# A change to a kernel

A Trainium2 kernel in raw Bass. Each change is traced through the code before it is run; then its result is given, and at the end why.

## The inputs

The reference program's inputs, by name, type and shape:

~~~text
x: float32 [32, 128, 2048]
cond_128: float32 [32, 128]
fside_S_0: float32 [128]
L0_cond_weight: float32 [128, 32, 9]
L0_cond_c_weight: float32 [128, 128]
L1_cond_W0: float32 [128, 128]
L1_cond_b0: float32 [128]
L1_cond_W1: float32 [128, 128]
L1_cond_b1: float32 [128]
L1_cond_W2: float32 [128, 8]
L1_cond_b2: float32 [8]
L1_cond_weight: float32 [8, 128, 128, 1]
L1_cond_bias_k: float32 [8, 128]
L2_cond_W0: float32 [128, 128]
L2_cond_b0: float32 [128]
L2_cond_W1: float32 [128, 128]
L2_cond_b1: float32 [128]
L2_cond_W2: float32 [128, 8]
L2_cond_b2: float32 [8]
L2_cond_weight: float32 [8, 128, 128, 1]
L2_cond_bias_k: float32 [8, 128]
L3_cond_weight: float32 [128, 32, 9]
L3_cond_c_weight: float32 [128, 128]
~~~

## The kernel

This version passes the check below. Parts that the changes do not touch are left out, as marked.

~~~python
from contextlib import ExitStack
import concourse.bass as bass
from concourse import mybir
F32 = mybir.dt.float32
F32R = mybir.dt.float32r
ALU = mybir.AluOpType
ACT = mybir.ActivationFunctionType
AX = mybir.AxisListType
N, C, L = 32, 128, 2048
G = 4
GC = C // G
TAPS, PAD = 9, 4
PH = C // GC
S = L // PH
BLK = 64
ROWS = S // BLK
ROW = (ROWS + 2) * BLK
PLAIN = 1
SHIFTS = TAPS + PH - 1
TURNS = 3 * SHIFTS
ORDER = [*range(PH, 2 * PH), *range(PH), *range(2 * PH, SHIFTS)]
K = 8
D = 128
DMA = 16
RELAY = G * DMA
SQ = 32
RUNS = 4
FINE = 5
ATT = 2 * K
BIAS = 2 * G + 1
MIXED = K + 1
SAMPLES = N // G
PLANED = 2
def conditioned_residual_kernel(nc, x, cond, side, conv0_w, ctx0_w, mix1, mix2, conv3_w, ctx3_w, out):
    ctx = ExitStack()
    with ctx:
        def sb(name, shape, dt=F32):
            return ctx.enter_context(nc.sbuf_tensor(name, shape, dt))
        def sem(name):
            return ctx.enter_context(nc.semaphore(name))
        x_in = [sb(f"x_in{i}", [C, L]) for i in range(2)]
        x_planes = sb("x_planes", [C, PH, S])
        x_hi = [sb(f"x_hi{i}", [C, PH, ROW], F32R) for i in range(2)]
        x_lo = [sb(f"x_lo{i}", [C, PH, ROW], F32R) for i in range(2)]
        y_hi = sb("y_hi", [C, G, S], F32R)
        y_lo = sb("y_lo", [C, G, S], F32R)
        z_hi = sb("z_hi", [C, PH, ROW], F32R)
        z_lo = sb("z_lo", [C, PH, ROW], F32R)
        out_taps = sb("out_taps", [C, G, S])
        out_planes = sb("out_planes", [C, PH, S])
        out_sb = [sb(f"out_sb{i}", [C, L]) for i in range(2)]
        taps_hi = [sb(f"taps_hi{l}", [C, SHIFTS, C], F32R) for l in range(2)]
        taps_lo = [sb(f"taps_lo{l}", [C, SHIFTS, C], F32R) for l in range(2)]
        mix1_w = sb("mix1_w", [C, K, C])
# ... lines 55 to 76 left out
        taps_raw = [sb(f"taps_raw{l}", [C, TAPS, GC]) for l in range(2)]
# ... lines 78 to 104 left out
        ps = ctx.enter_context(nc.psum_tensor("ps", [C, 8, 512], F32))
# ... lines 106 to 150 left out
        agg_psum = sem("agg_psum")
        agg_done = sem("agg_done")
        mixed_psum = sem("mixed_psum")
        mixed_step = sem("mixed_step")
        mix2T_psum = sem("mix2T_psum")
        mix2T_done = sem("mix2T_done")
        halo_done = sem("halo_done")
        x0_halves = [sem(f"x0_half{h}") for h in range(2)]
        x_loaded = [sem(f"x_loaded{i}") for i in range(2)]
        x1_planed = sem("x1_planed")
        x_planed = sem("x_planed")
        x_hi_done = sem("x_hi_done")
        x_hi_edged = sem("x_hi_edged")
        x_lo_edged = sem("x_lo_edged")
        x_lo_done = sem("x_lo_done")
        conv0_done = sem("conv0_done")
        y_hi_done = sem("y_hi_done")
        y_lo_done = sem("y_lo_done")
        mats_step = sem("mats_step")
        mats_hi_done = sem("mats_hi_done")
        mats_lo_done = sem("mats_lo_done")
        prod_done = sem("prod_done")
        prod_summed = sem("prod_summed")
        prod_hi_done = sem("prod_hi_done")
        prod_lo_done = sem("prod_lo_done")
# ... lines 176 to 184 left out
        plain_ends = sem("plain_ends")
        far_zeroed = sem("far_zeroed")
        conv3_done = sem("conv3_done")
        out_act = sem("out_act")
        out_dve = sem("out_dve")
# ... lines 190 to 199 left out
        block = ctx.enter_context(nc.Block())
        def wait(eng, s, value):
            if not isinstance(value, int) or value > 0:
                eng.wait_ge(s, value)
        class Step:
            def __init__(self, half, parity):
                self.half, self.parity, self.i = half, parity, 2 * half + parity
            def has(self, d):
                return not isinstance(self.half, int) or 0 <= self.i + d < N
            def at(self, i):
                return isinstance(self.half, int) and self.i == i
            def par(self, d):
                return (self.parity + d) % 2
            def pair(self, d):
                return self.half + (self.parity + d) // 2
        LOOP = (2, (N - 4) // 2)
        ALL = [Step(i // 2, i % 2) for i in range(N + 1)]
        def bank(t, d):
            return G * t.par(d)
        def fine(t, d):
            return t.has(d) and not (isinstance(t.half, int) and t.i + d < FINE)
        def prod_at(t, d):
            if t.at(-d):
                return ps[:, 6:7, 384:512]
            if t.at(1 - d):
                return ps[:, 0:1, 0:C]
            return ps[:, bank(t, d - 1):bank(t, d - 1) + G, 0:2 * C if fine(t, d) else C]
        def planes(buf, s):
            return buf[:, PH * s.start:PH * s.stop].rearrange("c (s p) -> c p s", p=PH)
        def half(h):
            return slice(h * S // 2, (h + 1) * S // 2)
        def rows_half(buf, h):
            return buf.rearrange("c p (a b) -> c p a b", a=ROWS)[:, :, :, h * BLK // 2:(h + 1) * BLK // 2]
        def x_half(buf, h):
            return buf[:, h * L // 2:(h + 1) * L // 2].rearrange("c (b a p) -> c p a b", p=PH, a=ROWS)
        def plain(t, d):
            return isinstance(t.half, int) and (t.i + d < PLAIN or t.i + d == N - 1)
        def home(t, d):
            return slice(1, S + 1) if plain(t, d) else slice(BLK, BLK + S)
        def edges(buf):
            v = buf[:, :, :].rearrange("c p (a b) -> c p a b", b=BLK)
            return ((v[:, :, 0, 1:BLK], v[:, :, ROWS, 0:BLK - 1]), (v[:, :, ROWS + 1, 0:BLK - 1], v[:, :, 1, 1:BLK]))
        def x_order(t, d, buf):
            return buf.rearrange("c (s p) -> c p s", p=PH) if plain(t, d) else \
                buf.rearrange("c (b a p) -> c p a b", p=PH, a=ROWS)
        def row_order(t, d, buf):
            return buf if plain(t, d) else buf.rearrange("c p (a b) -> c p a b", a=ROWS)
        z_last = (x_hi[0], x_lo[0])
        def z_home(t, d):
            return z_last if t.at(N - 1 - d) else (z_hi, z_lo)
        HALF = S // 2
        last_taps = x_in[0][:, 0:4 * HALF].rearrange("c (h g s) -> c h g s", h=2, g=2)
        last_mid = x_in[1][:, :].rearrange("c (h g s) -> c h g s", h=2, g=G)
        last_out = x_planes[:, :, :].rearrange("c p s -> c (p s)").rearrange("c (h g s) -> c h g s", h=2, g=G)
        def blocks(mid):
            return mid.rearrange("c (p o b) -> c b o p", p=PH, o=SQ // PH)
        def columns_of(mid):
            return mid.rearrange("c (p r j) -> c j p r", p=PH, r=SQ)
        def positions(run):
            return run.rearrange("c (j s p) -> c j p s", s=SQ, p=PH)
        def last_bank(h):
            return G * (1 - h)
        def phase_columns(w, l, p):
            view = w[l][:, p:p + TAPS, :]
            return view[:, :, GC * p:GC * p + GC] if l == 0 else view[:, :, p:C:PH]
        def rows(r):
            return slice(GC * r, GC * r + GC)
        def first_part(p, h):
            return mix_w[0][rows(p), :, h, :].bitcast(F32), prod[:, h, :].bitcast(F32)
        def spreads(t, d):
            return RELAY * (t.pair(d) + t.par(d))
        @block.sync
        def _(sp):
            def load_x(t, d):
                b = t.i + d
                if isinstance(b, int) and b - 2 < PLANED:
                    wait(sp, x_lo_done, b - 1)
                else:
                    sp.wait_ge(x_planed, b - 1 - PLANED)
                sp.dma_start(x_in[t.par(d)][:, :], x[b]).then_inc(x_loaded[t.par(d)], DMA)
            def relay_out(t, d, phases=range(PH)):
                b = t.i + d
                sp.wait_ge(out_act, 2 * (b + 1))
                sp.wait_ge(out_dve, 2 * (b + 1))
                wait(sp, out_woven, b)
                for p in phases:
                    sp.dma_start(out_planes[:, p, :], out_taps[p:C:PH, :, :]).then_inc(out_relaid, DMA)
            def store(t, d):
                b = t.i + d
                sp.wait_ge(out_woven, b + 1)
                sp.dma_start(out[b].rearrange("(g o) x -> o g x", g=G), out_sb[t.par(d)][:, :]).then_inc(out_stored[t.par(d)], DMA)
            def spread_first():
                sp.wait_ge(prod_hi_done, 1)
                for p in range(2):
                    sp.dma_start(*first_part(p, 0)).then_inc(first_hi, DMA)
                sp.wait_ge(prod_lo_done, 1)
                for p in range(2):
                    sp.dma_start(*first_part(p, 1)).then_inc(first_lo, DMA)
            def spread_mix_w(t, d):
                b = t.i + d
                sp.wait_ge(prod_hi_done, b + 1)
                sp.wait_ge(prod_lo_done, b + 1)
                wait(sp, mix_done, PH * (b - 1))
                for p in range(PH):
                    sp.dma_start(mix_w[t.par(d)][rows(p), :, :, :].rearrange("o g h z -> o g (h z)").bitcast(F32),
                                 prod[:, :, :].rearrange("m h z -> m (h z)").bitcast(F32))\
                      .then_inc(mix_w_spread[t.par(d)], DMA)
            def one(t):
                if t.has(-2):
                    relay_out(t, -2)
                if t.has(3):
                    load_x(t, 3)
                if t.at(2):
                    spread_mix_w(t, 0)
                if t.has(-2):
                    store(t, -2)
                if t.has(1) and not t.at(1):
                    spread_mix_w(t, 1)
# ... lines 318 to 329 left out
            sp.dma_start(mix1_w[:, :, :], mix1[6].rearrange("k o i -> o k i")).then_inc(mix1_arrived, DMA)
            sp.dma_start(x_in[1][:, :], x[1]).then_inc(x_loaded[1], DMA)
            zero = Step(0, 0)
            spread_first()
# ... lines 334 to 339 left out
            def store_group(h, g):
                if g >= 2:
                    sp.wait_ge(last_runs[h], g + 1)
                else:
                    sp.wait_ge(last_biased[h], g + 1)
                sp.dma_start(out[N - 1, rows(g), h * L // 2:(h + 1) * L // 2].rearrange("o (i x) -> o i x", i=RUNS),
                             last_out[:, h, g, :]).then_inc(out_stored[1], DMA)
            store_group(0, 2)
            store_group(0, 3)
            store_group(0, 0)
            store_group(0, 1)
            for g in range(G - 1):
                store_group(1, g)
            sp.wait_ge(out_stored[0], DMA * (N // 2 - 1))
            sp.wait_ge(woven_stored, 2 * DMA)
            sp.wait_ge(out_stored[1], DMA * (N // 2 - 1 + 2 * G))
        @block.gpsimd
        def _(pool):
            def plane_x(t, d):
                b = t.i + d
                pool.wait_ge(x_loaded[t.par(d)], DMA * (t.pair(d) + t.par(d)))
                pool.wait_ge(x_lo_done, b)
                pool.wait_ge(x_hi_done, b)
                pool.tensor_copy(row_order(t, d, x_planes[:, :, :]), x_order(t, d, x_in[t.par(d)][:, :])).then_inc(x_planed, 1)
            def weave_out(t, d):
                b = t.i + d
                pool.wait_ge(out_relaid, RELAY * (b + 1))
                if b + 3 < N:
                    if fine(t, 1):
                        pool.wait_ge(mats_lo_done, 2 * (b + 3 - FINE + 1))
                    else:
                        pool.wait_ge(mats_step, 2 * K * (b + 4))
                wait(pool, out_stored[t.par(d)], DMA * t.pair(d))
                pool.tensor_copy(x_order(t, d, out_sb[t.par(d)][:, :]), row_order(t, d, out_planes[:, :, :]))\
                    .then_inc(out_woven, 1)
            def first_planes(t, d):
                pool.wait_ge(x_loaded[t.par(d)], DMA * (t.pair(d) + t.par(d)))
                pool.wait_ge(x_hi_done, 2)
                pool.wait_ge(x_lo_done, 2)
                for h in range(2):
                    if h == 0:
                        pool.wait_ge(z_hi_done, 1)
                    else:
                        pool.wait_ge(y_hi_done, G + 1)
                        pool.wait_ge(prod_lo_done, 2)
                    last = pool.tensor_copy(rows_half(x_planes[:, :, :], h), x_half(x_in[t.par(d)], h))
                last.then_inc(x_planed, 1)
            def one(t):
                if t.has(1):
                    plane_x(t, 1)
                if t.has(-2):
                    weave_out(t, -2)
            pool.memset(y_hi[:, 0, :].bitcast(F32), 0.0).then_inc(zeros_done, 1)
            pool.memset(ident[:, :], 0.0).then_inc(ident_step, 1)
            pool.wait_ge(ident_step, 1)
            pool.affine_select(out=ident[:, :], in_=ident[:, :], compare_op=ALU.not_equal, fill=1.0, base=0,
                               pattern=[[-1, C]], channel_multiplier=1).then_inc(ident_step, 1)
            pool.memset(ones[:, :], 1.0).then_inc(ident_step, 1)
            for w in (taps_hi[0], taps_lo[0]):
                pool.memset(w[:, 0:PH - 1, :].bitcast(F32), 0.0).then_inc(taps_zeroed[0], 1)
                pool.memset(w[:, TAPS:SHIFTS, :].bitcast(F32), 0.0).then_inc(taps_zeroed[0], 1)
            for buf in x_hi + x_lo + [z_hi, z_lo]:
                pool.memset(buf[:, :, 0:S + 2:S + 1].bitcast(F32), 0.0).then_inc(halo_done, 1)
            pool.memset(key_pair[:, K:2 * K], 0.0).then_inc(key_zeroed, 1)
            pool.memset(att_block, 0.0).then_inc(att_padded, 1)
# ... lines 405 to 407 left out
            for l, m in enumerate((mix1, mix2)):
                pool.dma_start(bias_k[K * l:K * l + K, :], m[7]).then_inc(bias_k_in, DMA)
            def spread_first():
                pool.wait_ge(prod_hi_done, 1)
                pool.dma_start(*first_part(PH - 1, 0)).then_inc(first_hi_pool, DMA)
                pool.wait_ge(prod_lo_done, 1)
                for p in range(2, PH):
                    pool.dma_start(*first_part(p, 1)).then_inc(first_lo_pool, DMA)
            def end_rows(i):
                pool.wait_ge(conv0_done, G * (i + 1))
                for buf in (x_hi[i % 2], x_lo[i % 2]):
                    pool.memset(buf[:, :, S + 1:S + 2].bitcast(F32), 0.0).then_inc(plain_ends, 1)
            def store_woven(h):
                pool.wait_ge(halves_woven, h + 1)
                pool.dma_start(out[N - 2, :, h * L // 2:(h + 1) * L // 2].rearrange("(g o) x -> o g x", g=G),
                               out_sb[0][:, h * L // 2:(h + 1) * L // 2]).then_inc(woven_stored, DMA)
            for buf in x_hi + x_lo + [z_hi, z_lo]:
                pool.memset(buf[:, :, ROW - 1:ROW].bitcast(F32), 0.0).then_inc(far_zeroed, 1)
            spread_first()
            first_planes(ALL[1], 1)
            for t in ALL[2:N]:
                if t.i >= N - 2:
                    end_rows(t.i - 1)
                one(t)
            store_woven(0)
            store_woven(1)
        HALOS = 6
        @block.scalar
        def _(act):
            def high_x(t, d):
                b, p = t.i + d, t.par(d)
                act.wait_ge(x_planed, b + 1 - PLANED)
                act.wait_ge(conv0_done, G * (b - 1))
                act.activation(x_hi[p][:, :, home(t, d)], x_planes[:, :, :], ACT.Copy).then_inc(x_hi_done, 1)
                if not plain(t, d):
                    act.wait_ge(x_hi_done, b + 1)
                    for o, i in edges(x_hi[p]):
                        last = act.activation(o, i.bitcast(F32), ACT.Copy)
                    last.then_inc(x_hi_edged, 1)
            def edges_low_x(t, d):
                b, p = t.i + d, t.par(d)
                act.wait_ge(x_lo_done, b + 1)
                for o, i in edges(x_lo[p]):
                    last = act.activation(o, i.bitcast(F32), ACT.Copy)
                last.then_inc(x_lo_edged, 1)
            def edges_z(t):
                for z, done in ((z_hi, z_hi_done), (z_lo, z_lo_done)):
                    act.wait_ge(done, 2 * (t.i + 1))
                    for o, i in edges(z):
                        last = act.activation(o, i.bitcast(F32), ACT.Copy)
                last.then_inc(z_edged, 1)
            def plane_x1(h):
                act.wait_ge(x_loaded[1], DMA)
                act.activation(rows_half(x_planes[:, :, :], h), x_half(x_in[1], h), ACT.Copy).then_inc(x1_planed, 1)
            def high_x1():
                act.wait_ge(x1_planed, 2)
                act.activation(x_hi[1][:, :, BLK:BLK + S], x_planes[:, :, :], ACT.Copy).then_inc(x_hi_done, 1)
                act.wait_ge(x_hi_done, 2)
                for o, i in edges(x_hi[1]):
                    last = act.activation(o, i.bitcast(F32), ACT.Copy)
                last.then_inc(x_hi_edged, 1)
            def high_y(t):
                b = t.i
                for g in range(G):
                    act.wait_ge(conv0_done, G * b + g + 1)
                    act.activation(y_hi[:, g, :], ps[:, bank(t, 0) + g, :], ACT.Identity,
                                   bias=bias_tab[:, b, g:g + 1]).then_inc(y_hi_done, 1)
            def high_z(t):
                b = t.i
                if t.at(0):
                    act.wait_ge(bias_tab_done, 3)
                for h in range(2):
                    act.wait_ge(mix_done, PH * b + 2 * h + 2)
                    k = bank(t, 0) + 2 * h
                    act.activation(z_home(t, 0)[0][:, 2 * h:2 * h + 2, home(t, 0)], ps[:, k:k + 2, :], ACT.Identity,
                                   bias=bias_tab[:, b, 2 * G:BIAS]).then_inc(z_hi_done, 1)
            def evac_out(t, d):
                b = t.i + d
                wait(act, out_relaid, RELAY * b)
                for g in range(2):
                    act.wait_ge(conv3_done, G * b + g + 1)
                    act.activation(out_taps[:, g, :], ps[:, bank(t, d) + g, :], ACT.Identity,
                                   bias=bias_tab[:, b, G + g:G + g + 1]).then_inc(out_act, 1)
            def taps_high(l, p):
                act.wait_ge(taps_zeroed[l], 4)
                act.wait_ge(taps_raw_step[l], 2)
                act.activation(phase_columns(taps_hi, l, p), taps_raw[l][:, :, :], ACT.Copy)\
                   .then_inc(taps_hi_done[l], 1)
            def spread_first():
                act.wait_ge(prod_hi_done, 1)
                act.dma_start(*first_part(2, 0)).then_inc(first_hi, DMA)
            def gelus(m):
                act.wait_ge(hidden_psum, m + 1)
                act.wait_ge(mlp_cols_done, 1)
                for l in range(2):
                    o, h = hid[l][m], ps[:, 6, 64 + 32 * (2 * m + l):96 + 32 * (2 * m + l)]
                    if m == 1:
                        o = o.rearrange("c (a n) -> c a n", a=G)
                        h = h.rearrange("c (a n) -> c a n", a=1).to_broadcast([C, G, N])
                    act.activation(o, h, ACT.Gelu, bias=mlp_b[l][m]).then_inc(hidden_done, 1)
            def mix2_transposed(h):
                act.wait_ge(mix2T_psum, h + 1)
                act.activation(mix2_wT[:, 4 * h:4 * h + 4, :].rearrange("i k o -> i (k o)"), ps[:, 4 + h, :],
                               ACT.Copy).then_inc(mix2T_done, 1)
            def high_mats(t, d):
                b = t.i + d
                act.wait_ge(prod_done, G * b)
                for n, (hi, mat) in enumerate(((mat1_hi[:, :], mat1), (mat2T_parts[:, 0, :], mat2T))):
                    act.wait_ge(mats_step, 2 * K * b + 2 * (K - 1) + n + 1)
                    act.activation(hi, mat[:, :], ACT.Copy).then_inc(mats_hi_done, 1)
            def one(t):
                if fine(t, 1):
                    high_mats(t, 1)
                if t.has(0):
                    high_y(t)
                if t.has(1):
                    high_x(t, 1)
                if t.at(N - 1):
                    high_z(t)
                    evac_out(t, -1)
                else:
                    evac_out(t, -1)
                    if t.at(1):
                        high_z(t)
                    if not plain(t, 1):
                        edges_low_x(t, 1)
                    if not t.at(1):
                        high_z(t)
                    if not plain(t, 0):
                        edges_z(t)
            def relay_last():
                act.wait_ge(out_act, 2 * (N - 1))
                act.wait_ge(out_dve, 2 * (N - 1))
                act.wait_ge(out_woven, N - 2)
                for p in range(2, PH):
                    act.dma_start(out_planes[:, p, :], out_taps[p:C:PH, :, :]).then_inc(out_relaid, DMA)
            def evac_last(h):
                for g in range(2, G):
                    act.wait_ge(last_conv_done[h], g + 1)
                    act.activation(last_taps[:, h, g - 2, :], ps[:, last_bank(h) + g, 0:HALF], ACT.Identity,
                                   bias=bias_tab[:, N - 1, G + g:G + g + 1]).then_inc(last_evac[h], 1)
            def bias_last():
                for g in range(2):
                    act.wait_ge(last_runs[1], g + 1)
                    o = last_out[:, 1, g, :]
                    act.activation(o, o, ACT.Identity, bias=bias_tab[:, N - 1, G + g:G + g + 1])\
                       .then_inc(last_biased[1], 1)
            def weave_half(h):
                if h == 0:
                    act.wait_ge(out_relaid, RELAY * (N - 1))
                    act.wait_ge(out_stored[0], DMA * (N // 2 - 1))
                act.activation(x_half(out_sb[0], h), rows_half(out_planes[:, :, :], h), ACT.Copy).then_inc(halves_woven, 1)
            def product_out(t, d):
                act.wait_ge(prod_lo_done, t.i + d)
                act.wait_ge(prod_done, G * (t.i + d + 1))
                act.activation(prod_sum[:, :], prod_at(t, d)[:, 0, :], ACT.Copy).then_inc(prod_summed, 1)
            act.dma_start(conv_in[0], conv0_w).then_inc(conv_w_in[0], DMA)
            act.dma_start(cond_in, cond).then_inc(cond_arrived, DMA)
# ... lines 566 to 578 left out
            for r in range(G):
                at = (GC + SAMPLES) * r
                act.activation(own_samples[rows(r), :], ident[rows(r), at:at + SAMPLES], ACT.Copy).then_inc(own_done, 1)
            act.wait_ge(condT_psum, 1)
            act.activation(condT, ps[:, 6, 0:N], ACT.Copy).then_inc(condT_done, 1)
            for p in range(PH):
                taps_high(0, p)
            act.wait_ge(mlp_cols_psum, 1)
            act.activation(mlp_col[:, N:N + 5], ps[:, 6, N:N + 5], ACT.Copy).then_inc(mlp_cols_done, 1)
            gelus(0)
            gelus(1)
# ... lines 590 to 595 left out
            for l in range(2):
                act.activation(ctxT[l], ps[:, 7, 128 * l:128 * l + 128], ACT.Copy).then_inc(ctxT_done, 1)
            mix2_transposed(0)
            mix2_transposed(1)
            act.wait_ge(agg_psum, 1)
            act.activation(agg[:, :], ps[:, 6, 320:320 + N], ACT.Copy).then_inc(agg_done, 1)
            plane_x1(0)
            plane_x1(1)
# ... lines 604 to 610 left out
            act.wait_ge(mixed_psum, 1)
            act.activation(bias_tab[:, 0:N, 2 * G], ps[:, 5, 0:N], ACT.Copy).then_inc(bias_tab_done, 1)
            act.wait_ge(bias_tab_done, 3)
            spread_first()
# ... lines 615 to 624 left out
            weave_half(0)
            weave_half(1)
            evac_last(1)
            bias_last()
            act.wait_ge(last_runs[1], G)
            act.dma_start(out[N - 1, rows(G - 1), L // 2:L].rearrange("o (i x) -> o i x", i=RUNS), last_out[:, 1, G - 1, :])\
               .then_inc(out_stored[1], DMA)
        @block.vector
        def _(dve):
            def low_x(t, d):
                b, p = t.i + d, t.par(d)
                dve.wait_ge(x_hi_done, b + 1)
                dve.tensor_tensor(out=x_lo[p][:, :, home(t, d)], in0=x_planes[:, :, :],
                                  in1=x_hi[p][:, :, home(t, d)].bitcast(F32), op=ALU.subtract).then_inc(x_lo_done, 1)
            def low_direct(b, s, p, done=False):
                last = dve.tensor_tensor(out=x_lo[b][:, p, 1 + s.start:1 + s.stop], in0=planes(x_in[b], s)[:, p, :],
                                         in1=x_hi[b][:, p, 1 + s.start:1 + s.stop].bitcast(F32), op=ALU.subtract)
                if done:
                    last.then_inc(x_lo_done, 1)
            def low_y(t):
                b = t.i
                for g in range(G):
                    dve.wait_ge(y_hi_done, G * b + g + 1)
                    dve.scalar_tensor_tensor(out=y_lo[:, g, :], in0=ps[:, bank(t, 0) + g, :],
                                             scalar=bias_tab[:, b, g:g + 1],
                                             in1=y_hi[:, g, :].bitcast(F32), op0=ALU.add, op1=ALU.subtract)\
                       .then_inc(y_lo_done, 1)
# ... lines 652 to 660 left out
            def evac_out(t, d):
                b = t.i + d
                wait(dve, out_relaid, RELAY * b)
                for g in range(2, G):
                    dve.wait_ge(conv3_done, G * b + g + 1)
                    dve.tensor_scalar(out_taps[:, g, :], ps[:, bank(t, d) + g, :],
                                      bias_tab[:, b, G + g:G + g + 1], None, ALU.add).then_inc(out_dve, 1)
            def mix_matrices(t, d, steps=range(K)):
                b = t.i + d
                wait(dve, prod_done, G * b)
                for k in steps:
                    if t.at(-d):
# ... lines 673 to 684 left out
            def low_mats(t, d):
                b = t.i + d
                for n, (lo, hi, mat) in enumerate(((mat1_lo[:, :], mat1_hi[:, :], mat1),
                                                    (mat2T_parts[:, 1, :], mat2T_parts[:, 0, :], mat2T))):
                    dve.wait_ge(mats_step, 2 * K * b + 2 * (K - 1) + n + 1)
                    dve.wait_ge(mats_hi_done, 2 * (b - FINE) + n + 1)
                    dve.tensor_tensor(out=lo, in0=mat[:, :], in1=hi.bitcast(F32), op=ALU.subtract)\
                       .then_inc(mats_lo_done, 1)
            def split_product(t, d):
# ... lines 694 to 700 left out
                elif not t.at(-d):
                    dve.wait_ge(mix_w_spread[t.par(d - 1)], spreads(t, d - 1))
                if not t.at(1 - d):
                    dve.tensor_reduce(out=prod_sum[:, :], in_=prod_at(t, d).rearrange("m r (h z) -> m z h r", z=C), axis=AX.XY,
# ... lines 705 to 711 left out
            def turn_taps(l):
                dve.wait_ge(conv_w_in[l], DMA)
                dve.transpose(taps_raw[l][:, :, :], conv_in[l].rearrange("o c t -> o t c")).then_inc(taps_raw_step[l], 1)
                dve.wait_ge(fold_done, 1)
                dve.wait_ge(taps_raw_step[l], 1)
                dve.tensor_tensor(out=taps_raw[l][:, PAD, :], in0=taps_raw[l][:, PAD, :], in1=fold[:, :], op=ALU.add)\
                   .then_inc(taps_raw_step[l], 1)
            def taps_low(l, p):
                dve.wait_ge(taps_hi_done[l], p + 1)
                dve.tensor_tensor(out=phase_columns(taps_lo, l, p), in0=taps_raw[l][:, :, :],
                                  in1=phase_columns(taps_hi, l, p).bitcast(F32), op=ALU.subtract)\
                   .then_inc(taps_lo_done[l], 1)
            def one(t):
                if t.has(1):
                    mix_matrices(t, 1)
                if fine(t, 1):
                    low_mats(t, 1)
                if t.has(0):
                    low_y(t)
                if t.has(1):
                    split_product(t, 1)
                if t.has(1) and not t.at(2):
                    low_x(t, 1)
                if t.at(N - 1):
                    low_z(t)
                    evac_out(t, -1)
                else:
                    evac_out(t, -1)
                    if t.at(2):
                        low_x(t, 1)
                    low_z(t)
# ... lines 743 to 755 left out
            def bias_first_half():
                for g in range(2):
                    dve.wait_ge(last_runs[0], g + 1)
                    o = last_out[:, 0, g, :]
                    dve.tensor_scalar(o, o, bias_tab[:, N - 1, G + g:G + g + 1], None, ALU.add)\
                       .then_inc(last_biased[0], 1)
            def second(t):
                low_y(t)
                mix_matrices(t, 1)
                evac_out(t, -1)
                low_x(t, 1)
                low_z(t)
                split_product(t, 1)
            def ctx_columns(l):
                dve.scalar_tensor_tensor(
                    out=ctx_cols[l],
                    in0=ps[:, 7, 256 + N * l:256 + N * l + N].rearrange("c (a n) -> c a n", a=1).to_broadcast([C, G, N]),
                    scalar=side_col,
                    in1=of_group[:, :].rearrange("c (g a) -> c g a", a=1).to_broadcast([C, G, N]),
                    op0=ALU.add, op1=ALU.mult).then_inc(ctx_cols_done, 1)
# ... lines 776 to 786 left out
            for h in range(2):
                dve.wait_ge(x0_halves[h], DMA)
                last = dve.tensor_copy(x_hi[0][:, :, 1 + half(h).start:1 + half(h).stop], planes(x_in[0], half(h)))
            last.then_inc(x_hi_done, 1)
            dve.wait_ge(taps_zeroed[0], 4)
            for p in range(PH):
                taps_low(0, p)
            turn_taps(1)
            dve.wait_ge(x_hi_done, 1)
            low_direct(0, half(0), slice(0, 1))
            low_direct(0, half(1), slice(0, 1))
            dve.wait_ge(logits_psum, 1)
            for l in range(2):
                dve.tensor_reduce(out=att_max[l], in_=ps[:, 6, 192 + K * l:192 + K * l + K], axis=AX.X, op=ALU.max,
                                  negate=True).then_inc(max_done, 1)
            low_direct(0, half(0), slice(1, 2))
            dve.wait_ge(exp_done, 2)
# ... lines 804 to 852 left out
        @block.tensor
        def _(pe):
            def conv_turns(first_bank, l, hi, lo, done, turns, step):
                for n in turns:
                    k, d = n // SHIFTS, ORDER[n % SHIFTS]
                    w, a = ((taps_hi[l], hi), (taps_lo[l], hi), (taps_hi[l], lo))[k]
                    c = step * (d // PH)
                    for g in range(G):
                        tile = pe.matmul(ps[:, first_bank + g, :], w[rows(g), d, :],
                                         a[rows(g), d % PH, c:c + S], start=(n == 0), stop=(n == TURNS - 1))
                        if n == TURNS - 1:
                            tile.then_inc(done, 1)
            def conv0(t, turns=range(TURNS)):
                b = t.i
                if turns[0] == 0:
                    pe.wait_ge(x_hi_done, b + 1)
                    if t.at(N - 1):
                        pe.wait_ge(plain_ends, 2)
                    wait(pe, out_act, 2 * (b - 1))
                    wait(pe, out_dve, 2 * (b - 1))
                for low in (False, True):
                    part = [n for n in turns if (n >= 2 * SHIFTS) == low]
                    if low and part and part[0] == 2 * SHIFTS:
                        pe.wait_ge(x_lo_done, b + 1)
                    inside = part if plain(t, 0) else [n for n in part if n % (2 * SHIFTS) < PH]
                    across = [n for n in part if n not in inside]
                    x = (x_hi[t.par(0)], x_lo[t.par(0)])
                    conv_turns(bank(t, 0), 0, *x, conv0_done, inside, 1 if plain(t, 0) else BLK)
                    if across:
                        if t.at(PLAIN):
                            pe.wait_ge(far_zeroed, HALOS)
                        pe.wait_ge(x_lo_edged if low else x_hi_edged, b + 1 - PLAIN)
                        conv_turns(bank(t, 0), 0, *x, conv0_done, across, BLK)
            def conv3(t, d, turns=range(TURNS)):
                b = t.i + d
                if turns[0] == 0:
                    pe.wait_ge(z_lo_done, 2 * (b + 1))
                    if not plain(t, d):
                        if t.at(PLAIN - d):
                            pe.wait_ge(far_zeroed, HALOS)
                        pe.wait_ge(z_edged, b + 1 - PLAIN)
                    if t.at(1):
                        pe.wait_ge(taps_hi_done[1], PH)
                    if t.at(1) or t.at(2):
                        pe.wait_ge(prod_summed, b + 2)
                conv_turns(bank(t, d), 1, z_hi, z_lo, conv3_done, turns, 1 if plain(t, d) else BLK)
            def last_conv(h):
                if h == 0:
                    pe.wait_ge(z_lo_done, 2 * N)
                    pe.wait_ge(plain_ends, 4)
                else:
                    pe.wait_ge(out_act, 2 * (N - 1))
                    pe.wait_ge(out_dve, 2 * (N - 1))
                for n in range(TURNS):
                    k, d = n // SHIFTS, n % SHIFTS
                    w, a = ((taps_hi[1], z_last[0]), (taps_lo[1], z_last[0]), (taps_hi[1], z_last[1]))[k]
                    s = d // PH + HALF * h
                    for g in range(G):
                        tile = pe.matmul(ps[:, last_bank(h) + g, 0:HALF], w[rows(g), d, :],
                                         a[rows(g), d % PH, s:s + HALF], start=(n == 0), stop=(n == TURNS - 1))
                        if n == TURNS - 1:
                            tile.then_inc(last_conv_done[h], 1)
            def product(t, d):
                b = t.i + d
                pe.wait_ge(mats_step, 2 * K * (b + 1))
                at = prod_at(t, d)
                if t.at(-d) or t.at(1 - d):
                    if t.at(1 - d):
                        pe.wait_ge(z_lo_done, 1)
                    pe.matmul(at[:, 0, :], mat1[:, :], mat2T[:, :], start=True, stop=True).then_inc(prod_done, G)
                elif not fine(t, d):
                    if t.at(2 - d):
                        pe.wait_ge(z_lo_done, 2 * b)
                    else:
                        pe.wait_ge(y_lo_done, G * b)
                    for r in range(G):
                        pe.matmul(at[:, r, :], mat1[rows(r), :], mat2T[rows(r), :], start=True, stop=True)\
                          .then_inc(prod_done, 1)
                else:
                    pe.wait_ge(mats_lo_done, 2 * (b - FINE + 1))
                    pe.wait_ge(y_lo_done, G * b)
                    for n, w in enumerate((mat1_hi, mat1_lo)):
                        for r in range(G):
                            part = pe.matmul(at[:, r, :], w[rows(r), :], mat2T_parts[rows(r), :, :].rearrange("m h z -> m (h z)"),
                                             start=(n == 0), stop=(n == 1))
                            if n == 1:
                                part.then_inc(prod_done, 1)
            def mix(t):
# ... lines 941 to 947 left out
                else:
                    pe.wait_ge(mix_w_spread[t.par(0)], spreads(t, 0))
                if t.has(1) and not (t.at(0) or t.at(1)):
                    pe.wait_ge(prod_summed, b + 2)
                for n, (g, h, a) in enumerate(terms):
                    if t.at(0) and n == 2 * G:
                        pe.wait_ge(first_lo, 2 * DMA)
                        pe.wait_ge(first_lo_pool, 2 * DMA)
                    for p in range(PH):
                        tile = pe.matmul(ps[:, bank(t, 0) + p, :], w[rows(p), g, h, :], a[rows(p), g, :],
                                         start=(n == 0), stop=(n == 3 * G - 1))
                        if n == 3 * G - 1:
                            tile.then_inc(mix_done, 1)
            MID = TURNS // 2
            LATER = 20
            def one(t):
                if t.at(2):
                    conv0(t, range(20))
                    product(t, 0)
                    conv0(t, range(20, TURNS))
                elif t.has(0) and not t.at(1):
                    conv0(t)
                if t.at(1):
                    conv3(t, -1, range(SHIFTS))
                    pe.wait_ge(taps_lo_done[1], PH)
                    conv3(t, -1, range(SHIFTS, TURNS))
                    mix(t)
                    return
                mid = MID + 4 if t.at(2) else MID if t.at(N - 1) else LATER
                if t.has(-1):
                    conv3(t, -1, range(mid))
                if t.has(1):
                    product(t, 1)
                if t.at(N - 1):
                    mix(t)
                if t.has(-1):
                    conv3(t, -1, range(mid, TURNS))
                if t.has(0) and not t.at(N - 1):
                    mix(t)
            def mix2_transposes(h):
                pe.wait_ge(mix2_arrived, DMA)
                pe.wait_ge(att_tab_done, 1)
                for k in range(4):
                    last = pe.transpose(ps[:, 4 + h, 128 * k:128 * k + 128], mix2_in[:, 4 * h + k, :], ident[:, :])
                last.then_inc(mix2T_psum, 1)
            def mixed_bias(k):
                if k == 0:
# ... lines 995 to 1000 left out
                if k == MIXED - 1:
                    last.then_inc(mixed_psum, 1)
            def contexts():
                pe.wait_ge(ctxT_done, 2)
                pe.wait_ge(att_tab_done, 1)
                for l in range(2):
                    last = pe.matmul(ps[:, 7, 256 + N * l:256 + N * l + N], ctxT[l], condT, start=True, stop=True)
                last.then_inc(ctx_psum, 1)
            def conv_biases():
                pe.wait_ge(ctx_cols_done, 2)
                pe.wait_ge(columns_done, 2)
                for l in range(2):
                    last = pe.matmul(ps[:, 7, 128 * l:128 * l + 128], columns[l],
                                     ctx_cols[l].rearrange("c g n -> c (g n)"), start=True, stop=True)
                last.then_inc(bias_psum, 1)
            def hidden(m):
                pe.wait_ge(hidden_w_in[m], 2 * DMA)
# ... lines 1018 to 1021 left out
                for l in range(2):
                    at = 64 + 32 * (2 * m + l)
                    last = pe.matmul(ps[:, 6, at:at + 32], mlp_w[l][m], condT if m == 0 else hid[l][0],
                                     start=True, stop=True)
                last.then_inc(hidden_psum, 1)
            def logits():
                pe.wait_ge(hidden_done, 4)
# ... lines 1029 to 1033 left out
                for l in range(2):
                    last = pe.matmul(o, hid[l][1], key_pair[:, K * l:K * l + ATT], start=False, stop=(l == 1))
                last.then_inc(logits_psum, 1)
            def spread_attention():
                pe.wait_ge(spread_done, 1)
                pe.wait_ge(ctxT_done, 2)
                for r in range(G):
                    pe.matmul(ps[:, G + r, 384:512], ones[rows(r), :], spread[rows(r), :, :].rearrange("n m k -> n (m k)"),
                              start=True, stop=True).then_inc(att_tab_psum, 1)
            def keep_busy(n, banks=range(G)):
                for i in range(n):
                    pe.matmul(ps[:, banks[i % len(banks)], :], y_hi[:, 0, 0:C], y_hi[:, 0, :], start=True, stop=True)
# ... lines 1046 to 1100 left out
_INS = ['x', 'cond_128', 'fside_S_0', 'L0_cond_weight', 'L0_cond_c_weight',
# ... lines 1102 to 1104 left out
def kernel(**inputs):
# ... lines 1106 to 1111 left out
    for name in _INS:
# ... lines 1113 to 1116 left out
        a[name] = nc.dram_tensor(f"in_{name}", v.shape, _mybir.dt.from_np(v.dtype), kind="ExternalInput").ap()
    out = nc.dram_tensor("out", (N, C, L), F32, kind="ExternalOutput").ap()
# ... lines 1119 to 1124 left out
~~~

## The check

Each version is built for the chip and then run in the instruction-level simulator with its race detector on. The run must end, and the outputs must be finite and agree with the reference within bounds. A version can fail by a data race, a semaphore race, a deadlock, NaN or inf, wrong values, a read of memory that it has not written, or a refusal by the build. The simulator fills memory that was never written with NaN and refuses most reads of bytes that still belong to an earlier tile.

## Change 1, to the kernel above

~~~diff
--- before.py
+++ after.py
@@ -19,6 +19,9 @@
 SHIFTS = TAPS + PH - 1
 TURNS = 3 * SHIFTS
 ORDER = [*range(PH, 2 * PH), *range(PH), *range(2 * PH, SHIFTS)]
+WHOLE = [*range(PH, 2 * PH), PH - 1, 2 * PH]
+PARTIAL = PH - 1
+FIRST_MIXED = 2
 K = 8
 D = 128
 DMA = 16
@@ -39,7 +42,7 @@
         def sem(name):
             return ctx.enter_context(nc.semaphore(name))
         x_in = [sb(f"x_in{i}", [C, L]) for i in range(2)]
-        x_planes = sb("x_planes", [C, PH, S])
+        x_full = [sb(f"x_full{i}", [C, PH, ROW]) for i in range(2)]
         x_hi = [sb(f"x_hi{i}", [C, PH, ROW], F32R) for i in range(2)]
         x_lo = [sb(f"x_lo{i}", [C, PH, ROW], F32R) for i in range(2)]
         y_hi = sb("y_hi", [C, G, S], F32R)
@@ -160,6 +163,7 @@
         x1_planed = sem("x1_planed")
         x_planed = sem("x_planed")
         x_hi_done = sem("x_hi_done")
+        x_full_edged = sem("x_full_edged")
         x_hi_edged = sem("x_hi_edged")
         x_lo_edged = sem("x_lo_edged")
         x_lo_done = sem("x_lo_done")
@@ -236,9 +240,16 @@
             return isinstance(t.half, int) and (t.i + d < PLAIN or t.i + d == N - 1)
         def home(t, d):
             return slice(1, S + 1) if plain(t, d) else slice(BLK, BLK + S)
-        def edges(buf):
+        def edges(buf, above=slice(0, PH), below=slice(0, PH)):
             v = buf[:, :, :].rearrange("c p (a b) -> c p a b", b=BLK)
-            return ((v[:, :, 0, 1:BLK], v[:, :, ROWS, 0:BLK - 1]), (v[:, :, ROWS + 1, 0:BLK - 1], v[:, :, 1, 1:BLK]))
+            return ((v[:, above, 0, 1:BLK], v[:, above, ROWS, 0:BLK - 1]),
+                    (v[:, below, ROWS + 1, 0:BLK - 1], v[:, below, 1, 1:BLK]))
+        def mixed(t, d):
+            return not isinstance(t.half, int) or t.i + d >= FIRST_MIXED
+        def split_edges(t, d, buf):
+            return edges(buf, slice(PH - 1, PH), slice(0, 1)) if mixed(t, d) else edges(buf)
+        def full_edges(buf):
+            return edges(buf, slice(0, PARTIAL), slice(1, PH))
         def x_order(t, d, buf):
             return buf.rearrange("c (s p) -> c p s", p=PH) if plain(t, d) else \
                 buf.rearrange("c (b a p) -> c p a b", p=PH, a=ROWS)
@@ -250,7 +261,7 @@
         HALF = S // 2
         last_taps = x_in[0][:, 0:4 * HALF].rearrange("c (h g s) -> c h g s", h=2, g=2)
         last_mid = x_in[1][:, :].rearrange("c (h g s) -> c h g s", h=2, g=G)
-        last_out = x_planes[:, :, :].rearrange("c p s -> c (p s)").rearrange("c (h g s) -> c h g s", h=2, g=G)
+        last_out = x_full[0][:, :, :].rearrange("c p s -> c (p s)")[:, 0:L].rearrange("c (h g s) -> c h g s", h=2, g=G)
         def blocks(mid):
             return mid.rearrange("c (p o b) -> c b o p", p=PH, o=SQ // PH)
         def columns_of(mid):
@@ -360,7 +371,14 @@
                 pool.wait_ge(x_loaded[t.par(d)], DMA * (t.pair(d) + t.par(d)))
                 pool.wait_ge(x_lo_done, b)
                 pool.wait_ge(x_hi_done, b)
-                pool.tensor_copy(row_order(t, d, x_planes[:, :, :]), x_order(t, d, x_in[t.par(d)][:, :])).then_inc(x_planed, 1)
+                pool.wait_ge(conv0_done, G * b)
+                x = x_full[t.par(d)]
+                pool.tensor_copy(row_order(t, d, x[:, :, home(t, d)]), x_order(t, d, x_in[t.par(d)][:, :])).then_inc(x_planed, 1)
+                if not plain(t, d):
+                    pool.wait_ge(x_planed, b + d + 1 - PLANED)
+                    for o, i in full_edges(x):
+                        last = pool.tensor_copy(o, i)
+                    last.then_inc(x_full_edged, 1)
             def weave_out(t, d):
                 b = t.i + d
                 pool.wait_ge(out_relaid, RELAY * (b + 1))
@@ -382,8 +400,12 @@
                     else:
                         pool.wait_ge(y_hi_done, G + 1)
                         pool.wait_ge(prod_lo_done, 2)
-                    last = pool.tensor_copy(rows_half(x_planes[:, :, :], h), x_half(x_in[t.par(d)], h))
+                    last = pool.tensor_copy(rows_half(x_full[t.par(d)][:, :, home(t, d)], h), x_half(x_in[t.par(d)], h))
                 last.then_inc(x_planed, 1)
+                pool.wait_ge(x_planed, 1)
+                for o, i in full_edges(x_full[t.par(d)]):
+                    last = pool.tensor_copy(o, i)
+                last.then_inc(x_full_edged, 1)
             def one(t):
                 if t.has(1):
                     plane_x(t, 1)
@@ -417,12 +439,16 @@
                 pool.wait_ge(conv0_done, G * (i + 1))
                 for buf in (x_hi[i % 2], x_lo[i % 2]):
                     pool.memset(buf[:, :, S + 1:S + 2].bitcast(F32), 0.0).then_inc(plain_ends, 1)
+                if i == N - 3:
+                    pool.memset(x_full[i % 2][:, :, S + 1:S + 2], 0.0).then_inc(plain_ends, 1)
             def store_woven(h):
                 pool.wait_ge(halves_woven, h + 1)
                 pool.dma_start(out[N - 2, :, h * L // 2:(h + 1) * L // 2].rearrange("(g o) x -> o g x", g=G),
                                out_sb[0][:, h * L // 2:(h + 1) * L // 2]).then_inc(woven_stored, DMA)
             for buf in x_hi + x_lo + [z_hi, z_lo]:
                 pool.memset(buf[:, :, ROW - 1:ROW].bitcast(F32), 0.0).then_inc(far_zeroed, 1)
+            for buf in x_full:
+                pool.memset(buf[:, :, 0:ROW:ROW - 1], 0.0).then_inc(far_zeroed, 1)
             spread_first()
             first_planes(ALL[1], 1)
             for t in ALL[2:N]:
@@ -432,22 +458,23 @@
             store_woven(0)
             store_woven(1)
         HALOS = 6
+        FAR = 8
         @block.scalar
         def _(act):
             def high_x(t, d):
                 b, p = t.i + d, t.par(d)
                 act.wait_ge(x_planed, b + 1 - PLANED)
                 act.wait_ge(conv0_done, G * (b - 1))
-                act.activation(x_hi[p][:, :, home(t, d)], x_planes[:, :, :], ACT.Copy).then_inc(x_hi_done, 1)
+                act.activation(x_hi[p][:, :, home(t, d)], x_full[p][:, :, home(t, d)], ACT.Copy).then_inc(x_hi_done, 1)
                 if not plain(t, d):
                     act.wait_ge(x_hi_done, b + 1)
-                    for o, i in edges(x_hi[p]):
+                    for o, i in split_edges(t, d, x_hi[p]):
                         last = act.activation(o, i.bitcast(F32), ACT.Copy)
                     last.then_inc(x_hi_edged, 1)
             def edges_low_x(t, d):
                 b, p = t.i + d, t.par(d)
                 act.wait_ge(x_lo_done, b + 1)
-                for o, i in edges(x_lo[p]):
+                for o, i in split_edges(t, d, x_lo[p]):
                     last = act.activation(o, i.bitcast(F32), ACT.Copy)
                 last.then_inc(x_lo_edged, 1)
             def edges_z(t):
@@ -458,10 +485,10 @@
                 last.then_inc(z_edged, 1)
             def plane_x1(h):
                 act.wait_ge(x_loaded[1], DMA)
-                act.activation(rows_half(x_planes[:, :, :], h), x_half(x_in[1], h), ACT.Copy).then_inc(x1_planed, 1)
+                act.activation(rows_half(x_full[1][:, :, BLK:BLK + S], h), x_half(x_in[1], h), ACT.Copy).then_inc(x1_planed, 1)
             def high_x1():
                 act.wait_ge(x1_planed, 2)
-                act.activation(x_hi[1][:, :, BLK:BLK + S], x_planes[:, :, :], ACT.Copy).then_inc(x_hi_done, 1)
+                act.activation(x_hi[1][:, :, BLK:BLK + S], x_full[1][:, :, BLK:BLK + S], ACT.Copy).then_inc(x_hi_done, 1)
                 act.wait_ge(x_hi_done, 2)
                 for o, i in edges(x_hi[1]):
                     last = act.activation(o, i.bitcast(F32), ACT.Copy)
@@ -634,7 +661,7 @@
             def low_x(t, d):
                 b, p = t.i + d, t.par(d)
                 dve.wait_ge(x_hi_done, b + 1)
-                dve.tensor_tensor(out=x_lo[p][:, :, home(t, d)], in0=x_planes[:, :, :],
+                dve.tensor_tensor(out=x_lo[p][:, :, home(t, d)], in0=x_full[p][:, :, home(t, d)],
                                   in1=x_hi[p][:, :, home(t, d)].bitcast(F32), op=ALU.subtract).then_inc(x_lo_done, 1)
             def low_direct(b, s, p, done=False):
                 last = dve.tensor_tensor(out=x_lo[b][:, p, 1 + s.start:1 + s.stop], in0=planes(x_in[b], s)[:, p, :],
@@ -862,12 +889,51 @@
                                          a[rows(g), d % PH, c:c + S], start=(n == 0), stop=(n == TURNS - 1))
                         if n == TURNS - 1:
                             tile.then_inc(done, 1)
+            def whole_turns(first_bank, l, hi, lo, turns, step, first):
+                for k, d in turns:
+                    w, a = ((taps_hi[l], hi), (taps_lo[l], hi), (taps_hi[l], lo))[k]
+                    c = step * (d // PH)
+                    for g in range(G):
+                        pe.matmul(ps[:, first_bank + g, :], w[rows(g), d, :], a[rows(g), d % PH, c:c + S],
+                                  start=(first and (k, d) == turns[0]), stop=False)
+            def partial_turns(first_bank, l, full, done, step):
+                for n in range(PARTIAL):
+                    for g in range(G):
+                        for p in range(PH):
+                            d = n if p <= n else n + TAPS
+                            c = step * (d // PH)
+                            tile = pe.matmul(ps[rows(p), first_bank + g, :], taps_raw[l][rows(g), d - p, :],
+                                             full[rows(g), d % PH, c:c + S], start=False, stop=(n == PARTIAL - 1))
+                        if n == PARTIAL - 1:
+                            tile.then_inc(done, 1)
+            def conv0_mixed(t, middle=None):
+                b = t.i
+                hi, lo, full = x_hi[t.par(0)], x_lo[t.par(0)], x_full[t.par(0)]
+                step = 1 if plain(t, 0) else BLK
+                near, far = WHOLE[:PH], WHOLE[PH:]
+                pe.wait_ge(x_hi_done, b + 1)
+                if t.at(N - 1):
+                    pe.wait_ge(plain_ends, 3)
+                wait(pe, out_act, 2 * (b - 1))
+                wait(pe, out_dve, 2 * (b - 1))
+                whole_turns(bank(t, 0), 0, hi, lo, [(k, d) for k in range(2) for d in near], step, True)
+                if not plain(t, 0):
+                    pe.wait_ge(x_hi_edged, b + 1 - PLAIN)
+                whole_turns(bank(t, 0), 0, hi, lo, [(k, d) for k in range(2) for d in far], step, False)
+                if not plain(t, 0):
+                    pe.wait_ge(x_full_edged, b + 1 - PLANED)
+                pe.wait_ge(x_lo_done, b + 1)
+                whole_turns(bank(t, 0), 0, hi, lo, [(2, d) for d in near], step, False)
+                if not plain(t, 0):
+                    pe.wait_ge(x_lo_edged, b + 1 - PLAIN)
+                whole_turns(bank(t, 0), 0, hi, lo, [(2, d) for d in far], step, False)
+                if middle:
+                    middle()
+                partial_turns(bank(t, 0), 0, full, conv0_done, step)
             def conv0(t, turns=range(TURNS)):
                 b = t.i
                 if turns[0] == 0:
                     pe.wait_ge(x_hi_done, b + 1)
-                    if t.at(N - 1):
-                        pe.wait_ge(plain_ends, 2)
                     wait(pe, out_act, 2 * (b - 1))
                     wait(pe, out_dve, 2 * (b - 1))
                 for low in (False, True):
@@ -880,7 +946,7 @@
                     conv_turns(bank(t, 0), 0, *x, conv0_done, inside, 1 if plain(t, 0) else BLK)
                     if across:
                         if t.at(PLAIN):
-                            pe.wait_ge(far_zeroed, HALOS)
+                            pe.wait_ge(far_zeroed, FAR)
                         pe.wait_ge(x_lo_edged if low else x_hi_edged, b + 1 - PLAIN)
                         conv_turns(bank(t, 0), 0, *x, conv0_done, across, BLK)
             def conv3(t, d, turns=range(TURNS)):
@@ -889,7 +955,7 @@
                     pe.wait_ge(z_lo_done, 2 * (b + 1))
                     if not plain(t, d):
                         if t.at(PLAIN - d):
-                            pe.wait_ge(far_zeroed, HALOS)
+                            pe.wait_ge(far_zeroed, FAR)
                         pe.wait_ge(z_edged, b + 1 - PLAIN)
                     if t.at(1):
                         pe.wait_ge(taps_hi_done[1], PH)
@@ -899,7 +965,7 @@
             def last_conv(h):
                 if h == 0:
                     pe.wait_ge(z_lo_done, 2 * N)
-                    pe.wait_ge(plain_ends, 4)
+                    pe.wait_ge(plain_ends, 5)
                 else:
                     pe.wait_ge(out_act, 2 * (N - 1))
                     pe.wait_ge(out_dve, 2 * (N - 1))
@@ -962,11 +1028,9 @@
             LATER = 20
             def one(t):
                 if t.at(2):
-                    conv0(t, range(20))
-                    product(t, 0)
-                    conv0(t, range(20, TURNS))
+                    conv0_mixed(t, lambda: product(t, 0))
                 elif t.has(0) and not t.at(1):
-                    conv0(t)
+                    conv0_mixed(t)
                 if t.at(1):
                     conv3(t, -1, range(SHIFTS))
                     pe.wait_ge(taps_lo_done[1], PH)
~~~

### Trace

1. Hunks, in order.
- Constants: WHOLE = [4,5,6,7,3,8], PARTIAL = 3, FIRST_MIXED = 2 (PH = 4, S = 512, BLK = 64, ROWS = 8, ROW = 640, SHIFTS = 12).
- `x_planes` [128,4,512] becomes two `x_full` [128,4,640]; new semaphore `x_full_edged`.
- `edges` gains phase slices; `mixed`, `split_edges` and `full_edges` are new; `last_out` moves to `x_full[0]`.
- Pool: `plane_x` gains a `conv0_done` wait, a new target, a wait on `x_planed` and edge copies; `first_planes` gains the same edges; `end_rows` gains a third memset; far columns of `x_full` are zeroed, counted on `far_zeroed`; FAR = 8.
- Scalar and vector: reads and writes of `x_planes` become `x_full[p]` at home; `split_edges` on x_hi and x_lo.
- PE: `whole_turns`, `partial_turns`, `conv0_mixed`; waits FAR, `plain_ends` 3 and 5; `one` uses `conv0_mixed` except at step 1 and the prologue.

2. Does the split of turns cover the convolution? Phase p needs shifts p to p+8. Shifts 3 to 8 serve all four phases and are WHOLE. `d = n if p <= n else n + TAPS`: n=0 gives d=0 for p=0 and d=9 for p=1,2,3; n=1 gives d=1 for p=0,1 and 10 for p=2,3; n=2 gives 2 for p=0,1,2 and 11 for p=3. Tap indices d-p are 0,8,7,6 / 1,0,8,7 / 2,1,0,8, all inside 0..8. Phase 0 gets 0,1,2 plus 3..8; phase 3 gets 9,10,11 plus 3..8. Nine taps each, so nothing is lost.

3. Does the accumulation in PSUM hold? `whole_turns` starts with `first and (k, d) == turns[0]`, once per bank, on 128 partitions and 512 columns. The Trainium skill's PSUM page says a matmul without the first flag adds where the bit is set, and bits are set per quadrant and column. The partial matmuls write `ps[rows(p), first_bank + g, :]` with `start=False`, so they add. Row group g always goes to bank first+g, so two row tiles never share a bank. The increment sits on the p=3 matmul of n=2, and matmuls complete in program order, so `conv0_done` covers p=0..2. Operands are fp32 [32,32] and [32,512], starting at partitions 0/32/64/96, which are legal tile positions. This place is sound.

4. Are the edge bytes right? Whole shifts 3 and 8 read phase 3 at block row 0 and phase 0 at row 9 of x_hi and x_lo; `split_edges` fills exactly those. Partial shifts read phases 0..2 at c=0 and phases 1..3 at c=128; `full_edges` fills slices 0:3 above and 1:4 below. Columns 0 and 639 come from `buf[:, :, 0:ROW:ROW - 1]`. Two such memsets plus six earlier give 8 = FAR.

5. Space: `x_full` is 20,480 bytes per partition against 8,192, a growth of 12,288. Many allocations are left out, so the total cannot be formed.

6. Who increments `x_planed`, and to what value? `first_planes(ALL[1], 1)` handles b=2 and ends in `last.then_inc(x_planed, 1)`: value 1. The pool loop is `for t in ALL[2:N]`, and `plane_x(t, 1)` handles b = t.i+1 = 3, 4, ..., 31, one increment each. After sample b is planed the value is b-1: 2 after b=3, 15 after b=16, 30 after b=31. Scalar's plane of x[1] uses another semaphore, `x1_planed`. Both readers agree with this count: `high_x` waits for `b + 1 - PLANED` = b-1, and `load_x` waits for `b - 1 - PLANED` = b-3, meaning x[b-2] is planed.

7. The new pool waits, first trip. `first_planes`: `pool.wait_ge(x_planed, 1)` after its own increment; value 1, met. It copies the edges and `x_full_edged` becomes 1.

8. Can pool and PE reach the next trip? `plane_x` at t.i=2, d=1, b=3 waits for `x_loaded[1]`, `x_lo_done` 3, `x_hi_done` 3 and `conv0_done` 12. Those need samples 0 to 2 split and convolved. `conv0_mixed` for b=2 needs `x_hi_done` 3, `x_hi_edged` 2, `x_full_edged` 1, `x_lo_done` 3, `x_lo_edged` 2. At step 1 scalar does `high_x` for 2 with edges, then `evac_out`, `high_z`, `edges_low_x`; vector's `second` does `low_x` for 2 before `low_z`. PE's step 1 issues `conv3` of 0 and `mix` of 1 before conv0 of 2. `product(t, 0)` now comes after the whole turns; `split_product` for 2 follows `low_x` and `low_z` in `second`, so vector does not need it earlier. Nothing printed closes a cycle here (the bodies of `split_product`, `mix_matrices`, `mix` and `low_z` are partly hidden).

9. The second trip's new wait. `plane_x` at b=3 issues its copy with `.then_inc(x_planed, 1)`, so the value becomes 2. Is it plain? `plain(t, 1)` needs b < 1 or b = 31; no. Then `pool.wait_ge(x_planed, b + d + 1 - PLANED)` where `b = t.i + d` already holds d. The value asked is 3 + 1 + 1 - 2 = 3. The semaphore stands at 2.

10. Could something else bring it to 3? The next printed increment is `plane_x` for b=4, later on the same pool queue behind this wait. No printed line on another engine increments `x_planed`. A hidden extra increment would make `high_x`'s wait for b-1 pass a sample early, so the printed waits speak against one. A middle trip, b=16, would ask 16 with 15 available; b=30 would ask 30 with 29. The off-by-one holds on every non-plain trip, and the pool queue stops at b=3.

11. What follows? `x_full_edged` stays at 1. PE at t.i=3 executes `pe.wait_ge(x_full_edged, b + 1 - PLANED)` = 2 and never passes. Pool also never reaches `weave_out` for sample 0, so `out_woven` stays 0 and sync's `store` waits for 1. Every engine ends up waiting.

12. Remaining places, briefly. Before the stop, is there a race on `x_full[1]`? The b=3 copy follows `x_lo_done` 3 and `x_hi_done` 3, so readers of x[1] are finished; conv0 of 1 reads x_hi and x_lo only. The far memsets touch columns 0 and 639, outside home 64..575. In `end_rows`, i = 29 = N-3 adds the third increment for x_full[1], so `plain_ends` counts 3 then 5, matching the waits, though it is never reached.

13. Weighing. The convolution split, PSUM flags and edge slices close. One fault is certain on every schedule: the pool waits for `x_planed` 3 when only its own later instruction could supply it. No earlier race or unwritten read showed up. The space total and hidden lines remain small doubts. The forecast is a hang at sample 3.

Verdict before the run: it deadlocks (chance of passing: 3 in 100).

### Result

The version deadlocked.

~~~text
DeadlockException: Deadlock detected!
simulate(): machine quiescent with 15 timeline(s) still parked — deadlock:
  Core 0: PL waits for an instruction of its own.
  The program has branches, so an instruction said to be still to come may never run.
  Core 0: PL is stuck at I-695 (TensorCopy, kernel.py:380): x_planed (Sem164) is 2 and must be >= 3. PL I-704 (TensorCopy, kernel.py:376) would 
~~~

## Trying a fix

Steps 9 and 10 found this fault: the message has PL parked at its own TensorCopy on `x_planed`, 2 where 3 is needed, because `b` already holds `d`. Its text is cut after I-704. The repair must ask for exactly the copy just issued.

~~~diff
--- before.py
+++ after.py
@@ -376,5 +376,5 @@
                 pool.tensor_copy(row_order(t, d, x[:, :, home(t, d)]), x_order(t, d, x_in[t.par(d)][:, :])).then_inc(x_planed, 1)
                 if not plain(t, d):
-                    pool.wait_ge(x_planed, b + d + 1 - PLANED)
+                    pool.wait_ge(x_planed, b + 1 - PLANED)
                     for o, i in full_edges(x):
                         last = pool.tensor_copy(o, i)
~~~

The wait now asks 2 at sample 3 and 29 at sample 30, the values that the copy in front of it supplies, so the edge copies still follow the planed data and `x_full_edged` can advance. The printed counts of `x_full_edged`, `plain_ends` and `far_zeroed` agree with their waits. What remains is a fault that the early stop hid, likely in a left-out line such as a reuse of `taps_raw`; a pass is expected. Chance of passing: 88 in 100.

The patched version passed the check.

The pass confirms the corrected wait and, with it, that the convolution split, edge copies and counts agree in the simulator; the patched version was not run on a chip. The patch cures the fault, adds no unneeded order and gives up no part of the change. The change's own `pool.wait_ge(conv0_done, G * b)` still asks more than reuse of `x_full` needs: `G * (b - 1)` covers sample b - 2. The fault in a left-out line that the try said remained did not show in the patched run.

## Why change 1 failed

The deciding rule comes from in-order issue on one engine: a wait that only a later instruction of the same stream can satisfy never ends. Before the change `plane_x` had no wait on its own semaphore, because its single copy had no Pool reader behind it; `high_x` on another engine did the waiting. A chip would hang too (not run), as the Trainium skill's debugging page lists unsatisfiable semaphore waits as a cause of hangs.

The trace in hindsight. The forecast was right, by the real cause. Step 9 decided it with "The value asked is 3 + 1 + 1 - 2 = 3. The semaphore stands at 2", and step 10 ruled out other printed increments. The first result settles step 8's doubt about reaching b = 3, since the copy there ran and `conv0_done` 12 was met; it also closes step 5's space total for this build, because simulation began. The patched version's pass bears out steps 2 to 4 on the split, PSUM flags and edges, and step 12's `plain_ends` counts, which the stop had kept from being reached. It also bears out what step 8 left open over the partly hidden `split_product`, `mix_matrices`, `mix` and `low_z`.

To carry over. When an added wait sits on the same engine as the increments it counts, compute its value for the first trip and compare it with the increments already issued on that queue, plus any that other engines can supply without waiting for an instruction behind this wait; check that an offset such as `d` is not already inside `b`.
